# A change to a kernel

A Trainium2 kernel in Tile for eight cores. Each change is traced through the code before it is run; then its result is given, and at the end why.

## The inputs

From the reference program:

~~~python
kernel_name = 'mk_adaln_attn_ffn_d1_seqx_r8_fb44ea'
~~~

The reference program's inputs, by name, type and shape, before any split over the cores:

~~~text
x: bfloat16 [64, 32, 512]
cond_128: bfloat16 [64, 128]
fside_S_0: bfloat16 [32]
L0_cond_W0: bfloat16 [128, 128]
L0_cond_b0: bfloat16 [128]
L0_cond_W1: bfloat16 [128, 128]
L0_cond_b1: bfloat16 [128]
L0_cond_W2: bfloat16 [128, 8]
L0_cond_b2: bfloat16 [8]
L0_cond_weight: bfloat16 [8, 32, 32, 1]
L0_cond_bias_k: bfloat16 [8, 32]
L0_attn_Wq: bfloat16 [512, 512]
L0_attn_Wkv: bfloat16 [512, 32]
L0_attn_Wo: bfloat16 [512, 512]
L0_cond2_weight: bfloat16 [32, 8, 9]
L0_cond2_c_weight: bfloat16 [32, 128]
L0_ffn_W_org: bfloat16 [512, 512]
L0_ffn_lora_down: bfloat16 [8, 512, 64]
L0_ffn_lora_up: bfloat16 [8, 64, 512]
L0_ffn_lora_keys: bfloat16 [8, 128]
L0_ffn_Wq: bfloat16 [128, 512]
~~~

## The kernel

This version passes the check below. Lines that stand in the diff are not repeated here, as marked.

~~~python
import ml_dtypes
import numpy as np
import concourse.bass as bass
from concourse import mybir
from concourse.libnrt import PhysicalAddress, logical_to_physical_core_id
from concourse.replica_groups import get_dma_mask_from_physical
BF = mybir.dt.bfloat16
FP = mybir.dt.float32
HF = mybir.dt.float16
ACTF = mybir.ActivationFunctionType
ALU = mybir.AluOpType
AX = mybir.AxisListType
ET = mybir.EngineType
def input_shard_spec():
    return {
        "x": (("core_a", "core_b", "hbm"), None, None),
        "cond_128": (("core_a", "core_b", "hbm"), None),
# ... lines 18 to 31 stand in the diff
    slopes = np.array([(2.0 ** (-0.25)) ** (i + 1) for i in range(32)], np.float32)
    q = np.arange(32)
    rel = (q[None, :] - q[:, None]).astype(np.float32)
    bias = slopes[None, :, None] * rel[:, None, :]
# ... lines 36 to 53 stand in the diff
    ):
        def sbt(name, shape, dt=BF):
            return sb.tile(shape, dt, name=name, tag=name)
        def ps(t, shape=(128, 512), dt=FP):
            return pp.tile(list(shape), dt, name=f"w{t}", tag=f"w{t}", bufs=2)
        def ps2(t):
            return pp.tile([128, 1024], FP, name=f"S{t}", tag=f"S{t}", bufs=1)
        def bc(ap, dim, n):
            a = ap.unsqueeze(dim)
# ... lines 63 to 182 stand in the diff
                    cs_ = slice(c * 128, (c + 1) * 128)
                    t_.matmul(pcT[:, cs_], lhsT=x[t][:, cs_], rhs=aggT[t][:].rearrange("p b o -> p (b o)"),
# ... lines 185 to 191 stand in the diff
                pkv = ps(t)
                for c in range(4):
                    t_.matmul(pkv[:, 0:128], lhsT=WkR[:, c, :], rhs=cT[:, c, :],
# ... lines 195 to 276 stand in the diff
                yT = sbt(f"yT{t}", [128, 4, 128])
                py = ps2(t)
                for c in range(4):
                    for tt in range(-1, 9):
                        for r in range(2):
                            rs = slice(64 * r, 64 * r + 64)
                            o = py[:, 512 * r + 66 * c:512 * r + 66 * c + 66]
                            if tt < 0:
                                t_.matmul(o, lhsT=ones[rs, :], rhs=dctx[t][rs, :], start=True, stop=False)
                            else:
                                t_.matmul(o, lhsT=xp[t][rs, c + tt:c + tt + 509:4], rhs=Wc[rs, tt, :],
                                          start=False, stop=(tt == 8))
                for r in range(2):
                    pv = py[:, 512 * r:512 * r + 264].rearrange("p (c n) -> p c n", c=4)
                    v.tensor_copy(ysr[t][:, :, 2 * r:2 * r + 2, 0], pv[:, :, 64:66])
                    s.copy(yT[:, :, 64 * r:64 * r + 64], pv[:, :, 0:64])
                st[t]["yT"] = yT
            def stage_router(t):
                pl = ps(t)
                for c in range(4):
                    t_.matmul(pl[:, 0:8], lhsT=ysr[t][:, c].rearrange("p b o -> p (b o)"), rhs=G[:, c, :],
                              start=(c == 0), stop=(c == 3))
                rm = sbt(f"rm{t}", [128, 1], FP)
                v.tensor_reduce(rm[:], pl[:, 0:8], AX.X, ALU.max, negate=True)
                re = sbt(f"re{t}", [128, 8], FP)
                rsum = sbt(f"rsum{t}", [128, 1], FP)
                s.activation(re[:], pl[:, 0:8], ACTF.Exp, bias=rm[:], accum_out=rsum[:])
                rr = sbt(f"rr{t}", [128, 1], FP)
                v.reciprocal(rr[:], rsum[:])
                co = sbt(f"co{t}", [128, 8, 64])
                v.tensor_scalar(co[:], bc(re[:], 2, 64), rr[:], None, ALU.mult)
                st[t]["co"] = co
            def stage_h(t):
                yT = st[t]["yT"]
                ph = ps(t)
                for n in range(4):
                    for c in range(4):
                        t_.matmul(ph[:, n * 128:(n + 1) * 128],
                                  lhsT=downc[:, c, n * 128:(n + 1) * 128], rhs=yT[:, c, :],
                                  start=(c == 0), stop=(c == 3))
                st[t]["ph"] = ph
            def stage_hs(t):
                ph, co = st[t]["ph"], st[t]["co"]
                pC = ps(t)
                for c in range(4):
                    t_.matmul(pC[:, 4 * c:4 * c + 4], lhsT=co[:, 2 * c:2 * c + 2, :].rearrange("p e r -> p (e r)"),
                              rhs=ident[:, 0:128:32], start=True, stop=True)
                Cc = sbt(f"Cc{t}", [128, 16], FP)
                v.tensor_copy(Cc[:], pC[:, 0:16])
                hs = sbt(f"hs{t}", [128, 4, 128])
                v.tensor_tensor(hs[:].rearrange("p c (b n) -> p (c b) n", b=4),
                                ph[:].rearrange("p (cb n) -> p cb n", n=32), bc(Cc[:], 2, 32), ALU.mult)
                st[t]["hs"] = hs
            def stage_base(t):
                yT = st[t]["yT"]
                po = ps2(t)
                for c in range(4):
                    t_.matmul(po[:, 0:512], lhsT=yT[:, c, :], rhs=WoT[:, c, :], start=(c == 0), stop=False)
# ... lines 335 to 423 stand in the diff
            stage_base(0)
# ... lines 425 to 439 stand in the diff
~~~

## The check

Each version is built for the chip and then run in the instruction-level simulator with its race detector on. The run must end, and the outputs must be finite and agree with the reference within bounds. A version can fail by a data race, a semaphore race, a deadlock, NaN or inf, wrong values, a read of memory that it has not written, or a refusal by the build. The simulator fills memory that was never written with NaN and refuses most reads of bytes that still belong to an earlier tile. Tile gives a tile its slot at its first write; tiles of one tag take their slots in the order in which the code first writes them, while other ready work may be reordered; a deadlock over slots is found when the kernel is built.

## Change 1, to the kernel above

~~~diff
--- before.py
+++ after.py
@@ -18,14 +18,13 @@
     }
 def _const_tables():
     p = np.arange(128)
-    a = np.zeros((128, 338), np.float32)
+    a = np.zeros((128, 270), np.float32)
     a[:, 0:128] = np.eye(128)
-    a[:, 128:192] = (p[:, None] // 32) == (np.arange(64)[None, :] // 16)
-    a[:, 192:196] = (p[:, None] // 32) == np.arange(4)[None, :]
-    a[:, 196:204] = 0.25 * ((p[:, None] // 16) == np.arange(8)[None, :])
-    a[:, 204:208] = ((p[:, None] % 32) // 8) == np.arange(4)[None, :]
-    a[:, 208:210] = ((p[:, None] // 32) % 2) == np.arange(2)[None, :]
-    a[:, 210:338] = (p[:, None] % 32) == (p[None, :] % 32)
+    a[:, 128:132] = (p[:, None] // 32) == np.arange(4)[None, :]
+    a[:, 132:136] = 0.25 * (((p[:, None] // 16) % 4) == np.arange(4)[None, :])
+    a[:, 136:140] = ((p[:, None] % 32) // 8) == np.arange(4)[None, :]
+    a[:, 140:142] = ((p[:, None] // 32) % 2) == np.arange(2)[None, :]
+    a[:, 142:270] = (p[:, None] % 32) == (p[None, :] % 32)
     sel = np.zeros((8, 256), np.float32)
     for t in range(2):
         sel[:, 128 * t:128 + 128 * t] = np.arange(8)[:, None] == (4 * t + p[None, :] // 32)
@@ -36,18 +35,40 @@
     bias = np.where((q[None, :] <= q[:, None])[:, None, :], bias, -1e30)
     hi = bias.astype(ml_dtypes.bfloat16)
     lo = np.where(bias > -1e29, bias - hi.astype(np.float32), 0.0)
-    b = np.zeros((64, 1024), np.float32)
-    b[0:32, 0:1024] = hi.astype(np.float32).reshape(32, 1024)
-    b[32:64, 0:1024] = lo.reshape(32, 1024)
-    return tuple(z.astype(ml_dtypes.bfloat16) for z in (a, b, sel))
+    b = np.zeros((128, 512), np.float32)
+    for j in range(2):
+        hs = [8 * n + 4 * j + i for n in (0, 2, 1, 3) for i in range(4)]
+        b[64 * j:64 * j + 32] = hi.astype(np.float32)[:, hs].reshape(32, 512)
+        b[64 * j + 32:64 * j + 64] = lo[:, hs].reshape(32, 512)
+    def split3(z):
+        r = []
+        for _ in range(3):
+            w = z.astype(ml_dtypes.bfloat16).astype(np.float32)
+            r.append(w)
+            z = z - w
+        return np.stack(r)
+    c = np.zeros((70, 1152), np.float32)
+    for gq in range(8):
+        h = 8 * (0, 2, 1, 3)[gq % 4] + 4 * (gq // 4) + p // 32
+        k = p % 32
+        sl = slice(128 * gq, 128 * gq + 128)
+        c[0:16, sl] = np.arange(16)[:, None] == (4 * (gq % 4) + p // 32)[None, :]
+        c[32:64, sl] = q[:, None] == k[None, :]
+        c[64:67, sl] = split3((slopes[h] * k).astype(np.float32))
+        c[67:70, sl] = split3(-slopes[h])
+    c[32:64, 1024:] = np.where(q[:, None] > (p % 32)[None, :], -1e30, 0.0)
+    c[64:67, 1024:] = 1.0
+    c[67:70, 1024:] = (p % 32)[None, :]
+    return tuple(z.astype(ml_dtypes.bfloat16) for z in (a, b, sel, c))
 def kernel(tc, ins, outs):
     nc = tc.nc
     v, s, g, t_, y_ = nc.vector, nc.scalar, nc.gpsimd, nc.tensor, nc.sync
     out = outs[0]
-    ta, tb, ts = _const_tables()
+    ta, tb, ts, tl = _const_tables()
     ca_d = nc.inline_tensor(ta, name="const_a")
     cs_d = nc.inline_tensor(ts, name="const_s")
     cb_d = nc.inline_tensor(tb, name="const_b")
+    cl_d = nc.inline_tensor(tl, name="const_l")
     with (
         tc.tile_pool(name="sb", bufs=1) as sb,
         tc.tile_pool(name="psum", bufs=1, space=bass.MemoryType.PSUM) as pp,
@@ -63,120 +84,135 @@
             sh = list(a.shape)
             sh[dim] = n
             return a.broadcast_to(sh)
-        recv = [sbt(f"recv{t}", [128, 8, 512]) for t in range(2)]
-        osb = [sbt(f"osb{t}", [128, 512]) for t in range(2)]
-        condT_b, cond = sbt("condTb", [128, 8]), sbt("cond", [8, 128])
-        W0b, W1b = sbt("W0b", [128, 128]), sbt("W1b", [128, 128])
-        W0, W1, W2 = sbt("W0", [128, 128], FP), sbt("W1", [128, 128], FP), sbt("W2", [128, 8], FP)
-        b0, b1, b2 = sbt("b0", [128, 1], FP), sbt("b1", [128, 1], FP), sbt("b2", [128, 8], FP)
-        ca, cb, csel = sbt("ca", [128, 338]), sbt("cb", [64, 1024]), sbt("csel", [8, 256])
+        recv = [sbt("recv0", [128, 8, 512])] + [sbt(f"recv1{k}", [128, 8, 256]) for k in range(2)]
+        osb = [sbt("osb0", [128, 512])] + [sbt(f"osb1{k}", [128, 256]) for k in range(2)]
+        condT, cond = sbt("condT", [128, 8]), sbt("cond", [8, 128])
+        W0, W1b, W2b = sbt("W0", [128, 128]), sbt("W1b", [128, 128]), sbt("W2b", [128, 8])
+        W1, W2 = sbt("W1", [128, 128], FP), sbt("W2", [128, 8], FP)
+        b0, b1, b2 = sbt("b0", [1, 128]), sbt("b1", [1, 128]), sbt("b2", [1, 8])
+        ca, cb, csel = sbt("ca", [128, 270]), sbt("cb", [128, 512]), sbt("csel", [8, 256])
+        cl = sbt("cl", [70, 1152])
         p32 = sbt("p32", [32, 465])
         x = [sbt(f"x{t}", [128, 512]) for t in range(2)]
         Wq, Wkv, Wo = sbt("Wq", [128, 4, 512]), sbt("Wkv", [128, 4, 32]), sbt("Wo", [128, 4, 512])
         Worg, down, up = sbt("Worg", [128, 4, 512]), sbt("down", [128, 8, 4, 64]), sbt("up", [128, 4, 512])
         Wqf, keys = sbt("Wqf", [128, 512]), sbt("keys", [8, 128])
+        ones = sbt("ones", [128, 128])
+        xp = [sbt(f"xp{t}", [128, 520]) for t in range(2)]
+        ysr = [sbt(f"ysr{t}", [128, 4, 4, 32]) for t in range(2)]
         xr = ins["x"].rearrange("(t b) s h -> t (b s) h", t=2)
-        y_.dma_start(out=condT_b[:], in_=ins["cond_128"].rearrange("b d -> d b"))
-        y_.dma_start(out=W0b[:], in_=ins["L0_cond_W0"][:, :])
+        dum = sbt("dum", [128, 1], FP)
+        v.memset(dum[:], 0.0)
+        v.memset(ones[:], 1.0)
+        s.activation(dum[:], dum[:], ACTF.Gelu)
+        y_.dma_start(out=condT[:], in_=ins["cond_128"].rearrange("b d -> d b"))
+        y_.dma_start(out=W0[:], in_=ins["L0_cond_W0"][:, :])
+        y_.dma_start(out=b0[:], in_=ins["L0_cond_b0"][:].unsqueeze(0))
         y_.dma_start(out=W1b[:], in_=ins["L0_cond_W1"][:, :])
-        s.dma_start(out=p32[:, 0:256].rearrange("o (k i) -> o k i", k=8),
-                    in_=ins["L0_cond_weight"].rearrange("k o i one -> o k (i one)"))
-        s.dma_start(out=p32[:, 256:264], in_=ins["L0_cond_bias_k"].rearrange("k o -> o k"))
-        g.dma_start(out=b0[:], in_=ins["L0_cond_b0"][:].unsqueeze(1))
-        g.dma_start(out=W2[:], in_=ins["L0_cond_W2"][:, :])
-        g.dma_start(out=b1[:], in_=ins["L0_cond_b1"][:].unsqueeze(1))
-        g.dma_start(out=b2[:], in_=ins["L0_cond_b2"][:].partition_broadcast(128))
+        y_.dma_start(out=b1[:], in_=ins["L0_cond_b1"][:].unsqueeze(0))
+        g.dma_start(out=W2b[:], in_=ins["L0_cond_W2"][:, :])
+        g.dma_start(out=b2[:], in_=ins["L0_cond_b2"][:].unsqueeze(0))
+        g.dma_start(out=p32[:, 256:264], in_=ins["L0_cond_bias_k"].rearrange("k o -> o k"))
+        y_.dma_start(out=p32[:, 0:256].rearrange("o (k i) -> o k i", k=8),
+                     in_=ins["L0_cond_weight"].rearrange("k o i one -> o k (i one)"))
         y_.dma_start(out=ca[:], in_=ca_d[:, :])
         y_.dma_start(out=x[0][:], in_=xr[0])
         y_.dma_start(out=Wkv[:], in_=ins["L0_attn_Wkv"].rearrange("(c p) n -> p c n", p=128))
+        y_.dma_start(out=x[1][:], in_=xr[1])
+        y_.dma_start(out=cb[:], in_=cb_d[:, :])
         y_.dma_start(out=Wq[:], in_=ins["L0_attn_Wq"].rearrange("(c p) n -> p c n", p=128))
-        y_.dma_start(out=x[1][:], in_=xr[1])
         g.dma_start(out=p32[:, 264:336], in_=ins["L0_cond2_weight"].rearrange("o i t -> o (i t)"))
         g.dma_start(out=p32[:, 336:464], in_=ins["L0_cond2_c_weight"][:, :])
         g.dma_start(out=p32[:, 464:465], in_=ins["fside_S_0"][:].unsqueeze(1))
-        y_.dma_start(out=cb[:], in_=cb_d[:, :])
+        g.dma_start(out=cl[:], in_=cl_d[:, :])
+        y_.dma_start(out=Worg[:], in_=ins["L0_ffn_W_org"].rearrange("(c p) n -> p c n", p=128))
         g.dma_start(out=cond[:], in_=ins["cond_128"][:, :])
         g.dma_start(out=csel[:], in_=cs_d[:, :])
         g.dma_start(out=keys[:], in_=ins["L0_ffn_lora_keys"][:, :])
-        y_.dma_start(out=Wo[:], in_=ins["L0_attn_Wo"].rearrange("(c p) n -> p c n", p=128))
-        y_.dma_start(out=Worg[:], in_=ins["L0_ffn_W_org"].rearrange("(c p) n -> p c n", p=128))
+        wor = ins["L0_attn_Wo"].rearrange("(n m e) o -> n e m o", n=2, m=4)
+        for n in range(2):
+            y_.dma_start(out=Wo[64 * n:64 * n + 64], in_=wor[n])
+        y_.dma_start(out=Wqf[:], in_=ins["L0_ffn_Wq"][:, :])
         y_.dma_start(out=down[:].rearrange("p e c r -> p e (c r)"),
                      in_=ins["L0_ffn_lora_down"].rearrange("e (p c) r -> p e (c r)", c=4))
         y_.dma_start(out=up[:], in_=ins["L0_ffn_lora_up"].rearrange("(ch e) r o -> (e r) ch o", e=2))
-        y_.dma_start(out=Wqf[:], in_=ins["L0_ffn_Wq"][:, :])
         ident = ca[:, 0:128]
-        onesblk = ca[:, 128:192]
-        m4, m8, mg, m2 = ca[:, 192:196], ca[:, 196:204], ca[:, 204:208], ca[:, 208:210]
-        ind = ca[:, 210:338]
-        ones = sbt("ones", [128, 128])
-        g.memset(ones[:], 1.0)
-        xp = [sbt(f"xp{t}", [128, 520]) for t in range(2)]
-        ysr = [sbt(f"ysr{t}", [128, 4, 4, 32]) for t in range(2)]
-        for t in range(2):
-            g.memset(xp[t][:, 0:4], 0.0)
-            g.memset(xp[t][:, 516:520], 0.0)
-            g.memset(ysr[t][:], 0.0)
-        with tc.collective(replica_groups=[list(range(8))], shared_outs=[r[:] for r in recv], sems=2) as cc:
-            condT = sbt("condT", [128, 8], FP)
-            v.tensor_copy(condT[:], condT_b[:])
-            v.tensor_copy(W0[:], W0b[:])
+        m4, m8, mg, m2 = ca[:, 128:132], ca[:, 132:136], ca[:, 136:140], ca[:, 140:142]
+        ind = ca[:, 142:270]
+        with tc.collective(replica_groups=[list(range(8))], shared_outs=[r[:] for r in recv], sems=3) as cc:
+            p1 = ps(0)
+            t_.matmul(p1[:, 0:8], lhsT=W0[:], rhs=condT[:], start=True, stop=False)
+            t_.matmul(p1[:, 0:8], lhsT=b0[:], rhs=ones[0:1, 0:8], start=False, stop=True)
+            h1 = sbt("h1", [128, 8], FP)
+            s.activation(h1[:], p1[:, 0:8], ACTF.Gelu)
             v.tensor_copy(W1[:], W1b[:])
-            p1 = ps(0)
-            t_.matmul(p1[:, 0:8], lhsT=W0[:], rhs=condT[:], start=True, stop=True)
-            h1 = sbt("h1", [128, 8], FP)
-            s.activation(h1[:], p1[:, 0:8], ACTF.Gelu, bias=b0[:])
+            v.tensor_copy(W2[:], W2b[:])
             p2 = ps(1)
-            t_.matmul(p2[:, 0:8], lhsT=W1[:], rhs=h1[:], start=True, stop=True)
+            t_.matmul(p2[:, 0:8], lhsT=W1[:], rhs=h1[:], start=True, stop=False)
+            t_.matmul(p2[:, 0:8], lhsT=b1[:], rhs=ones[0:1, 0:8], start=False, stop=True)
             h2r = sbt("h2r", [128, 8, 32], FP)
-            s.activation(h2r[:], bc(p2[:, 0:8], 2, 32), ACTF.Gelu, bias=b1[:])
+            s.activation(h2r[:], bc(p2[:, 0:8], 2, 32), ACTF.Gelu)
+            s.activation(dum[:], dum[:], ACTF.Exp)
             p3 = ps(0)
             for t in range(2):
                 t_.matmul(p3[:, 8 * t:8 * t + 8],
                           lhsT=h2r[:, 4 * t:4 * t + 4, :].rearrange("p b o -> p (b o)"), rhs=W2[:],
-                          start=True, stop=True)
-            lg = sbt("lg", [128, 2, 8], FP)
-            v.tensor_tensor(lg[:], p3[:, 0:16].rearrange("p (t k) -> p t k", t=2), bc(b2[:], 1, 2), ALU.add)
-            lm = sbt("lm", [128, 2], FP)
-            v.tensor_reduce(lm[:], lg[:], AX.X, ALU.max)
-            v.tensor_tensor(lg[:], lg[:], bc(lm[:], 2, 8), ALU.subtract)
-            att = sbt("att", [128, 2, 8], FP)
-            s.activation(att[:], lg[:], ACTF.Exp)
-            ls = sbt("ls", [128, 2], FP)
-            v.tensor_reduce(ls[:], att[:], AX.X, ALU.add)
-            lr = sbt("lr", [128, 2], FP)
-            v.reciprocal(lr[:], ls[:])
-            v.tensor_tensor(att[:], att[:], bc(lr[:], 2, 8), ALU.mult)
+                          start=True, stop=False)
+                t_.matmul(p3[:, 8 * t:8 * t + 8], lhsT=ones[0:1, :], rhs=b2[:], start=False, stop=True)
             prep = ps(1)
             t_.matmul(prep[:, 0:264], lhsT=ind[0:32], rhs=p32[:, 0:264], start=True, stop=True)
+            lm = sbt("lm", [128, 2], FP)
+            v.tensor_reduce(lm[:], p3[:, 0:16].rearrange("p (t k) -> p t k", t=2), AX.X, ALU.max, negate=True)
+            att = sbt("att", [128, 2, 8], FP)
+            ls = sbt("ls", [128, 2], FP)
+            for t in range(2):
+                s.activation(att[:, t, :], p3[:, 8 * t:8 * t + 8], ACTF.Exp, bias=lm[:, t:t + 1],
+                             accum_out=ls[:, t:t + 1])
             prm = sbt("prm", [128, 264])
             v.tensor_copy(prm[:], prep[:, 0:264])
-            aggT, dagb = [], []
+            lr = sbt("lr", [128, 2], FP)
+            aggT, dagb, tmps = [], [], []
+            for t, e in ((0, v), (1, g)):
+                tmp = sbt(f"aggtmp{t}", [128, 8, 33], FP)
+                e.tensor_tensor(tmp[:, :, 0:32], prm[:, 0:256].rearrange("p (k i) -> p k i", k=8),
+                                bc(att[:, t, :], 2, 32), ALU.mult)
+                e.tensor_tensor(tmp[:, :, 32], prm[:, 256:264], att[:, t, :], ALU.mult)
+                tmps.append(tmp)
             for t in range(2):
-                tmp = sbt(f"aggtmp{t}", [128, 8, 33], FP)
-                v.tensor_tensor(tmp[:, :, 0:32], prm[:, 0:256].rearrange("p (k i) -> p k i", k=8),
-                                bc(att[:, t, :], 2, 32), ALU.mult)
-                v.tensor_tensor(tmp[:, :, 32], prm[:, 256:264], att[:, t, :], ALU.mult)
                 agg = sbt(f"agg{t}", [128, 33], FP)
-                v.tensor_reduce(agg[:], tmp[:].rearrange("p k i -> p i k"), AX.X, ALU.add)
+                v.tensor_reduce(agg[:], tmps[t][:].rearrange("p k i -> p i k"), AX.X, ALU.add)
+                if t == 0:
+                    v.reciprocal(lr[:], ls[:])
+                v.tensor_scalar(agg[:], agg[:], lr[:, t:t + 1], None, ALU.mult)
                 agt = sbt(f"agt{t}", [128, 32], FP)
                 v.transpose(agt[:], agg[:, 0:32])
                 ab = sbt(f"aggT{t}", [128, 4, 32], HF)
                 v.tensor_tensor(ab[:], bc(agt[:], 1, 4), bc(m4, 2, 32), ALU.mult)
                 aggT.append(ab)
                 db = sbt(f"dagb{t}", [128, 128], HF)
-                v.tensor_scalar(db[:], ident, agg[:, 32:33], None, ALU.mult)
+                s.activation(db[:], ident, ACTF.Copy, scale=agg[:, 32:33])
                 dagb.append(db)
             WkR = sbt("WkR", [128, 4, 128])
             for c in range(4):
                 g.tensor_copy(WkR[:, c, :].rearrange("p (h d) -> p h d", h=8), bc(Wkv[:, c, 0:16], 1, 8))
-            S = []
+            Rm = [[sbt(f"Rm{t}{j}", [70, 128]) for j in range(2)] for t in range(2)]
+            Vb = [sbt(f"Vb{t}", [128, 4, 68]) for t in range(2)]
             for t in range(2):
+                g.tensor_copy(Vb[t][:, :, 64:68], bc(m4, 1, 4))
+                for j in range(2):
+                    g.tensor_copy(Rm[t][j][:], cl[:, 1024:1152])
+            for t in range(2):
+                g.memset(xp[t][:, 0:4], 0.0)
+                g.memset(xp[t][:, 516:520], 0.0)
+                g.memset(ysr[t][:], 0.0)
+            S = [None, None]
+            st = [dict(), dict()]
+            def stage_sb(t):
                 sp = ps2(t)
                 for hf in range(2):
-                    t_.matmul(sp[:, hf * 512:(hf + 1) * 512], lhsT=ind[0:64],
-                              rhs=cb[:, hf * 512:(hf + 1) * 512], start=True, stop=False)
-                S.append(sp)
-            st = [dict(), dict()]
+                    t_.matmul(sp[:, hf * 512:(hf + 1) * 512], lhsT=ind[64 * hf:64 * hf + 64],
+                              rhs=cb[64 * hf:64 * hf + 64], start=True, stop=True, skip_group_check=True)
+                S[t] = sp
             def stage_a(t):
                 pcT = ps(t)
                 for c in range(4):
@@ -185,7 +221,8 @@
                               start=True, stop=False)
                     t_.matmul(pcT[:, cs_], lhsT=ones[:], rhs=dagb[t][:], start=False, stop=True)
                 cT = sbt(f"cT{t}", [128, 4, 128], HF)
-                s.copy(cT[:].rearrange("p c n -> p (c n)"), pcT[:])
+                s.copy(cT[:, 0:2].rearrange("p c n -> p (c n)"), pcT[:, 0:256])
+                v.tensor_copy(cT[:, 2:4].rearrange("p c n -> p (c n)"), pcT[:, 256:512])
                 st[t]["cT"] = cT
             def stage_kv(t):
                 cT = st[t]["cT"]
@@ -195,82 +232,95 @@
                               start=(c == 0), stop=(c == 3))
                 for c in range(4):
                     t_.matmul(pkv[:, 128:144], lhsT=cT[:, c, :], rhs=Wkv[:, c, 16:32], start=(c == 0), stop=(c == 3))
-                kR = sbt(f"kR{t}", [128, 128], HF)
-                v.tensor_copy(kR[:], pkv[:, 0:128])
+                Kb = sbt(f"Kb{t}", [128, 4, 4, 32], HF)
+                v.tensor_tensor(Kb[:], bc(pkv[:, 0:128].rearrange("p (b k) -> p b k", b=4), 2, 4),
+                                bc(bc(m8, 1, 4), 3, 32), ALU.mult)
                 Ve = sbt(f"Ve{t}", [128, 4, 16], HF)
                 v.tensor_tensor(Ve[:], bc(pkv[:, 128:144], 1, 4), bc(m4, 2, 16), ALU.mult)
-                Kb = sbt(f"Kb{t}", [128, 8, 128], HF)
-                g.tensor_tensor(Kb[:], bc(kR[:], 1, 8), bc(m8, 2, 128), ALU.mult)
                 st[t].update(Ve=Ve, Kb=Kb)
             def stage_q(t):
                 cT = st[t]["cT"]
                 pq = ps(t)
-                for n in range(4):
+                for i, n in enumerate((0, 2, 1, 3)):
                     for c in range(4):
-                        t_.matmul(pq[:, n * 128:(n + 1) * 128], lhsT=Wq[:, c, n * 128:(n + 1) * 128],
+                        t_.matmul(pq[:, i * 128:(i + 1) * 128], lhsT=Wq[:, c, n * 128:(n + 1) * 128],
                                   rhs=cT[:, c, :], start=(c == 0), stop=(c == 3))
                 qT = sbt(f"qT{t}", [128, 4, 128], HF)
                 s.copy(qT[:].rearrange("p c n -> p (c n)"), pq[:])
+                st[t].update(qT=qT)
+            def stage_v(t):
                 pv = ps(t)
                 t_.matmul(pv[:, 0:64], lhsT=ind, rhs=st[t]["Ve"][:].rearrange("p b d -> p (b d)"), start=True, stop=True)
-                Vb = sbt(f"Vb{t}", [128, 4, 4, 16])
-                v.tensor_tensor(Vb[:], bc(pv[:, 0:64].rearrange("p (b d) -> p b d", b=4), 2, 4),
+                v.tensor_tensor(Vb[t][:, :, 0:64].rearrange("p b (h d) -> p b h d", h=4),
+                                bc(pv[:, 0:64].rearrange("p (b d) -> p b d", b=4), 2, 4),
                                 bc(bc(m4, 1, 4), 3, 16), ALU.mult)
-                st[t].update(qT=qT, Vb=Vb)
             def stage_s(t):
                 qT, Kb = st[t]["qT"], st[t]["Kb"]
                 for n in range(4):
+                    for hf in range(2):
+                        for b in range(4):
+                            o = hf * 512 + n * 128
+                            t_.matmul(S[t][32 * b:32 * b + 32, o:o + 128],
+                                      lhsT=qT[64 * hf:64 * hf + 64, n, 32 * b:32 * b + 32],
+                                      rhs=Kb[64 * hf:64 * hf + 64, b].rearrange("p h k -> p (h k)"),
+                                      start=False, stop=True, skip_group_check=True)
+            def stage_stq(t):
+                qT, Kb = st[t]["qT"], st[t]["Kb"]
+                ST = [ps(t), ps(t)]
+                for b in range(4):
+                    for j in range(2):
+                        t_.matmul(ST[j][:].rearrange("p (n q) -> p n q", n=4)[:, :, 32 * b:32 * b + 32],
+                                  lhsT=Kb[64 * j:64 * j + 64, b].rearrange("p h k -> p (h k)"),
+                                  rhs=qT[64 * j:64 * j + 64, :, 32 * b:32 * b + 32],
+                                  start=True, stop=True, skip_group_check=True)
+                st[t]["ST"] = ST
+                st[t]["AT"] = [sbt(f"AT{t}{j}", [128, 4, 128]) for j in range(2)]
+            def stage_max(t, j):
+                mx = sbt(f"mx{t}{j}", [128, 16])
+                s3 = S[t][:].rearrange("p (h k) -> p h k", h=32)
+                with nc.allow_low_precision("row max rounded to bf16"):
+                    v.tensor_reduce(mx[:], s3[:, 16 * j:16 * j + 16], AX.X, ALU.max, negate=True)
+                st[t][f"mx{j}"] = mx
+            def stage_mt(t, j):
+                mx = st[t][f"mx{j}"]
+                pm = S[t][:, 512 * j:512 * j + 64].bitcast(BF)
+                t_.transpose(pm[0:16, 0:128], mx[:], ident)
+                s.copy(Rm[t][j][0:16, :], pm[0:16, 0:128])
+            def stage_exp(t, j):
+                ST, AT = st[t]["ST"][j], st[t]["AT"][j]
+                for k in range(4):
+                    gq = 4 * j + k
+                    t_.matmul(ST[:, 128 * k:128 * k + 128], lhsT=cl[:, 128 * gq:128 * gq + 128], rhs=Rm[t][j][:],
+                              start=False, stop=True, skip_group_check=True)
+                s.activation(AT[:].rearrange("p g n -> p (g n)"), ST[:], ACTF.Exp)
+            def stage_av(t, j):
+                AT = st[t]["AT"][j]
+                if j == 0:
+                    st[t]["pO"] = ps2(t)
+                    st[t]["oT"] = sbt(f"oT{t}", [128, 4, 128])
+                pO = st[t]["pO"]
+                for k in range(4):
                     for b in range(4):
-                        t_.matmul(S[t][32 * b:32 * b + 32, n * 256:(n + 1) * 256],
-                                  lhsT=qT[:, n, 32 * b:32 * b + 32], rhs=Kb[:, :, 32 * b:32 * b + 32],
-                                  start=False, stop=(n % 2 == 1))
-                mx = sbt(f"mx{t}", [128, 32])
-                s3 = S[t][:].rearrange("p (h k) -> p h k", h=32)
-                for hf in range(2):
-                    with nc.allow_low_precision("row max rounded to bf16"):
-                        v.tensor_reduce(mx[:, 16 * hf:16 * hf + 16], s3[:, 16 * hf:16 * hf + 16], AX.X, ALU.max, negate=True)
-                st[t]["mx"] = mx
-            def stage_exp(t):
-                mx = st[t]["mx"]
-                A = sbt(f"A{t}", [128, 1024])
-                for hf in range(2):
-                    t_.matmul(S[t][:, 512 * hf:512 * hf + 512], lhsT=ident, rhs=bc(mx[:, 16 * hf:16 * hf + 16], 2, 32),
-                              start=False, stop=True, skip_group_check=True)
-                    s.activation(A[:, 512 * hf:512 * hf + 512], S[t][:, 512 * hf:512 * hf + 512], ACTF.Exp)
-                st[t]["A"] = A
-            def stage_tr(t):
-                A = st[t]["A"]
-                pa = ps(t, (128, 1024), BF)
-                AT = sbt(f"AT{t}", [128, 8, 128])
-                for hf in range(2):
-                    for gq in range(4 * hf, 4 * hf + 4):
-                        t_.transpose(pa[:, gq * 128:(gq + 1) * 128], A[:, gq * 128:(gq + 1) * 128], ident)
-                    v.tensor_copy(AT[:, 4 * hf:4 * hf + 4].rearrange("p g n -> p (g n)"), pa[:, 512 * hf:512 * hf + 512])
-                st[t]["AT"] = AT
-            def stage_av(t):
-                AT, Vb = st[t]["AT"], st[t]["Vb"]
-                pd = ps2(t)
-                pD, pO = pd[:, 0:512], pd[:, 512:1024]
-                for gq in range(8):
-                    hf, ch = gq % 2, gq // 2
-                    t_.matmul(pD[64 * hf:64 * hf + 64, ch * 128:(ch + 1) * 128], lhsT=onesblk, rhs=AT[:, gq, :],
-                              start=True, stop=True, skip_group_check=True)
-                for b in range(4):
-                    for gq in range(8):
-                        hf, ch = gq % 2, gq // 2
-                        t_.matmul(pO[64 * hf:64 * hf + 64, ch * 128 + 32 * b:ch * 128 + 32 * b + 32],
-                                  lhsT=Vb[:, b].rearrange("p h d -> p (h d)"), rhs=AT[:, gq, 32 * b:32 * b + 32],
+                        t_.matmul(pO[32 * b:32 * b + 32, 512 * j + 68 * k:512 * j + 68 * k + 68],
+                                  lhsT=AT[:, k, 32 * b:32 * b + 32], rhs=Vb[t][:, b, :],
                                   start=True, stop=True, skip_group_check=True)
-                rD = sbt(f"rD{t}", [128, 512], FP)
-                s.activation(rD[:], pD, ACTF.Ln)
-                s.activation(rD[:], rD[:], ACTF.Exp, scale=-1.0)
-                oT = sbt(f"oT{t}", [128, 4, 128])
-                v.tensor_tensor(oT[:].rearrange("p c n -> p (c n)"), pO, rD[:], ALU.mult)
-                st[t]["oT"] = oT
+                po = pO[:, 512 * j:512 * j + 272].rearrange("p (g n) -> p g n", g=4)
+                rD = sbt(f"rD{t}{j}", [128, 4, 4], FP)
+                v.reciprocal(rD[:], po[:, :, 64:68])
+                on = sbt(f"on{t}{j}", [128, 256])
+                v.tensor_tensor(on[:].rearrange("p (g h d) -> p g h d", g=4, h=4),
+                                po[:, :, 0:64].rearrange("p g (h d) -> p g h d", h=4), bc(rD[:], 3, 16), ALU.mult)
+                st[t][f"on{j}"] = on
+            def stage_ot(t, j):
+                on, oT = st[t][f"on{j}"], st[t]["oT"]
+                pt = ps(t, (128, 1024), BF)
+                for k in range(2):
+                    t_.transpose(pt[:, 128 * k:128 * k + 128], on[:, 128 * k:128 * k + 128], ident)
+                s.copy(oT[:, j::2], pt[:, 0:256].rearrange("p (c n) -> p c n", c=2))
             def stage_o(t):
                 oT = st[t]["oT"]
                 px = ps(t)
-                for c in range(4):
+                for c in (0, 2, 1, 3):
                     t_.matmul(px[:], lhsT=oT[:, c, :], rhs=Wo[:, c, :], start=(c == 0), stop=(c == 3))
                 v.tensor_tensor(xp[t][:, 4:516], px[:], x[t][:], ALU.add)
             def stage_conv(t):
@@ -335,89 +385,125 @@
                 st[t]["po"] = po
             def stage_out(t):
                 po, hs = st[t]["po"], st[t]["hs"]
-                for c in range(4):
-                    t_.matmul(po[:, 0:512], lhsT=hs[:, c, :], rhs=up[:, c, :], start=False, stop=(c == 3))
-                v.tensor_tensor(osb[t][:], po[:, 0:512], xp[t][:, 4:516], ALU.add)
+                pieces = [(0, 0, 512)] if t == 0 else [(1, 0, 256), (2, 256, 512)]
+                for k, lo_, hi_ in pieces:
+                    for c in range(4):
+                        t_.matmul(po[:, lo_:hi_], lhsT=hs[:, c, :], rhs=up[:, c, lo_:hi_], start=False, stop=(c == 3),
+                                  skip_group_check=True)
+                    v.tensor_tensor(osb[k][:], po[:, lo_:hi_], xp[t][:, 4 + lo_:4 + hi_], ALU.add)
+            def send(pieces, first):
                 for arm in tc.SwitchCoreId([ET.Pool], n=128):
                     r = arm.logical % 8
                     root = logical_to_physical_core_id(arm.logical - r, arm.pa.node_id)
                     rpa = PhysicalAddress.from_phys(root)
-                    if r != 0:
-                        cc.remote_dma(recv[t][:, r], osb[t][:], pid=rpa.pnc, routing_id=rpa.rid,
-                                      dma_engine_mask=get_dma_mask_from_physical(arm.pa.phys, root),
-                                      remote_sem=cc.sems[t])
-                    else:
-                        if t == 0:
-                            cc.wait_entry_barrier(synchronizes=[])
-                        tot = sum(
-                            bin(get_dma_mask_from_physical(
-                                logical_to_physical_core_id(arm.logical + k, arm.pa.node_id), arm.pa.phys)).count("1")
-                            for k in range(1, 8))
-                        cc.wait_inc(cc.sems[t], tot, acquire=[recv[t][:]])
-            stage_a(0)
-            stage_a(1)
-            stage_kv(0)
-            stage_q(0)
-            stage_s(0)
-            stage_kv(1)
-            stage_q(1)
-            stage_exp(0)
-            stage_s(1)
-            stage_tr(0)
-            stage_exp(1)
-            prep2 = ps(1)
-            t_.matmul(prep2[:, 0:201], lhsT=ind[0:32], rhs=p32[:, 264:465], start=True, stop=True)
-            prm2 = sbt("prm2", [128, 201])
-            s.copy(prm2[:], prep2[:, 0:201])
-            E = sbt("convE", [128, 9, 4, 8])
-            wv = prm2[:, 0:72].rearrange("p (i t) -> p t i", i=8)
-            v.tensor_tensor(E[:], bc(wv, 2, 4), bc(bc(mg, 1, 9), 3, 8), ALU.mult)
-            ETr = sbt("convET", [128, 9, 32])
-            v.transpose(ETr[:].rearrange("p t o -> p (t o)"), E[:].rearrange("p t a b -> p (t a b)"))
-            Wc = sbt("Wc", [128, 9, 66])
-            v.tensor_tensor(Wc[:, :, 0:64].rearrange("p t (b o) -> p t b o", b=2), bc(ETr[:], 2, 2),
-                            bc(bc(m2, 1, 9), 3, 32), ALU.mult)
-            wsum = sbt("wsum", [128, 9], FP)
-            v.tensor_reduce(wsum[:], ETr[:], AX.X, ALU.add)
-            v.tensor_tensor(Wc[:, :, 64:66], bc(wsum[:], 2, 2), bc(m2, 1, 9), ALU.mult)
-            dctx = []
-            for t in range(2):
+                    for k in pieces:
+                        if r != 0:
+                            cc.remote_dma(recv[k][:, r], osb[k][:], pid=rpa.pnc, routing_id=rpa.rid,
+                                          dma_engine_mask=get_dma_mask_from_physical(arm.pa.phys, root),
+                                          remote_sem=cc.sems[k])
+                        else:
+                            if first and k == pieces[0]:
+                                cc.wait_entry_barrier(synchronizes=[])
+                            tot = sum(
+                                bin(get_dma_mask_from_physical(
+                                    logical_to_physical_core_id(arm.logical + q, arm.pa.node_id), arm.pa.phys)).count("1")
+                                for q in range(1, 8))
+                            cc.wait_inc(cc.sems[k], tot, acquire=[recv[k][:]])
+            def prep_conv():
+                prep2 = ps(1)
+                t_.matmul(prep2[:, 0:201], lhsT=ind[0:32], rhs=p32[:, 264:465], start=True, stop=True)
+                prm2 = sbt("prm2", [128, 201])
+                s.copy(prm2[:], prep2[:, 0:201])
+                E = sbt("convE", [128, 9, 4, 8])
+                wv = prm2[:, 0:72].rearrange("p (i t) -> p t i", i=8)
+                g.tensor_tensor(E[:], bc(wv, 2, 4), bc(bc(mg, 1, 9), 3, 8), ALU.mult)
+                ETr = sbt("convET", [128, 9, 32])
+                v.transpose(ETr[:].rearrange("p t o -> p (t o)"), E[:].rearrange("p t a b -> p (t a b)"))
+                Wc = sbt("Wc", [128, 9, 66])
+                g.tensor_tensor(Wc[:, :, 0:64].rearrange("p t (b o) -> p t b o", b=2), bc(ETr[:], 2, 2),
+                                bc(bc(m2, 1, 9), 3, 32), ALU.mult)
+                wsum = sbt("wsum", [128, 9], FP)
+                v.tensor_reduce(wsum[:], ETr[:], AX.X, ALU.add)
+                g.tensor_tensor(Wc[:, :, 64:66], bc(wsum[:], 2, 2), bc(m2, 1, 9), ALU.mult)
+                return prm2, Wc
+            def prep_ctx(t):
                 pr = ps(t)
                 t_.matmul(pr[:, 0:128], lhsT=csel[:, 128 * t:128 * t + 128], rhs=cond[:], start=True, stop=True)
                 cj = sbt(f"cj{t}", [128, 128], FP)
                 v.tensor_tensor(cj[:], pr[:, 0:128], prm2[:, 72:200], ALU.mult)
                 cs = sbt(f"cs{t}", [128, 1], FP)
                 v.tensor_reduce(cs[:], cj[:], AX.X, ALU.add)
-                v.tensor_tensor(cs[:], cs[:], prm2[:, 200:201], ALU.add)
+                g.tensor_tensor(cs[:], cs[:], prm2[:, 200:201], ALU.add)
                 dc = sbt(f"dctx{t}", [128, 66])
                 for r in range(2):
                     rs = slice(64 * r, 64 * r + 64)
-                    v.tensor_scalar(dc[rs, 0:64], ident[rs, rs], cs[rs], None, ALU.mult)
-                v.tensor_scalar(dc[:, 64:66], m2, cs[:], None, ALU.mult)
-                dctx.append(dc)
-            pk = ps(1)
-            t_.matmul(pk[:, 0:8], lhsT=keys[:], rhs=ident[0:8, 0:8], start=True, stop=True)
-            kT = sbt("kT", [128, 8])
-            v.tensor_copy(kT[:], pk[:, 0:8])
-            pg = ps(1)
-            for c in range(4):
-                t_.matmul(pg[:, 8 * c:8 * c + 8], lhsT=Wqf[:, c::4], rhs=kT[:], start=True, stop=True)
-            G = sbt("G", [128, 4, 8])
-            v.tensor_scalar(G[:].rearrange("p c e -> p (c e)"), pg[:, 0:32], float(1.0 / (32.0 * np.sqrt(128.0))), None, ALU.mult)
+                    g.tensor_scalar(dc[rs, 0:64], ident[rs, rs], cs[rs], None, ALU.mult)
+                g.tensor_scalar(dc[:, 64:66], m2, cs[:], None, ALU.mult)
+                return dc
+            def prep_router():
+                pk = ps(1)
+                t_.matmul(pk[:, 0:8], lhsT=keys[:], rhs=ident[0:8, 0:8], start=True, stop=True)
+                kT = sbt("kT", [128, 8])
+                s.copy(kT[:], pk[:, 0:8])
+                pg = ps(1)
+                for c in range(4):
+                    t_.matmul(pg[:, 8 * c:8 * c + 8], lhsT=Wqf[:, c::4], rhs=kT[:], start=True, stop=True)
+                G = sbt("G", [128, 4, 8])
+                s.activation(G[:].rearrange("p c e -> p (c e)"), pg[:, 0:32], ACTF.Copy,
+                             scale=float(1.0 / (32.0 * np.sqrt(128.0))))
+                return G
+            WoT = sbt("WoT", [128, 4, 512])
+            def prep_wot(c, t, eng):
+                pw = ps(t, (128, 1024), BF)
+                for oc in range(4):
+                    t_.transpose(pw[:, oc * 128:(oc + 1) * 128], Worg[:, oc, c::4], ident)
+                eng(WoT[:, c, :], pw[:, 0:512])
+            stage_a(0)
+            stage_sb(0)
+            stage_a(1)
+            stage_kv(0)
+            stage_sb(1)
+            stage_q(0)
+            stage_kv(1)
+            stage_v(0)
+            stage_s(0)
+            stage_stq(0)
+            stage_q(1)
+            stage_max(0, 0)
+            stage_v(1)
+            stage_max(0, 1)
+            stage_mt(0, 0)
+            stage_s(1)
+            stage_exp(0, 0)
+            stage_mt(0, 1)
+            stage_stq(1)
+            stage_max(1, 0)
+            stage_exp(0, 1)
+            stage_max(1, 1)
+            stage_av(0, 0)
+            stage_mt(1, 0)
+            stage_av(0, 1)
+            stage_exp(1, 0)
+            stage_mt(1, 1)
+            stage_ot(0, 0)
+            stage_exp(1, 1)
+            stage_ot(0, 1)
+            prm2, Wc = prep_conv()
+            dctx = [prep_ctx(t) for t in range(2)]
+            stage_av(1, 0)
+            stage_o(0)
+            prep_wot(0, 0, v.tensor_copy)
+            stage_av(1, 1)
+            G = prep_router()
             downc = sbt("downc", [128, 4, 512])
             for c in range(4):
                 g.tensor_copy(downc[:, c, :].rearrange("p (e r) -> p e r", e=8), down[:, :, c, :])
-            WoT = sbt("WoT", [128, 4, 512])
-            for c in range(4):
-                pw = ps(c % 2, (128, 1024), BF)
-                for oc in range(4):
-                    t_.transpose(pw[:, oc * 128:(oc + 1) * 128], Worg[:, oc, c::4], ident)
-                s.copy(WoT[:, c, :], pw[:, 0:512])
-            stage_av(0)
-            stage_tr(1)
-            stage_o(0)
-            stage_av(1)
+            stage_ot(1, 0)
+            prep_wot(1, 0, s.copy)
+            stage_ot(1, 1)
             stage_conv(0)
+            prep_wot(2, 0, s.copy)
+            prep_wot(3, 0, s.copy)
             stage_o(1)
             stage_router(0)
             stage_h(0)
@@ -425,15 +511,16 @@
             stage_conv(1)
             stage_hs(0)
             stage_out(0)
+            send([0], True)
             stage_router(1)
             stage_h(1)
             stage_base(1)
             stage_hs(1)
             stage_out(1)
+            send([1, 2], False)
         o4 = out.rearrange("(r t b) s h -> t (b s) r h", r=8, t=2)
-        for t in range(2):
-            for arm in tc.SwitchCoreId([ET.SP], n=128):
-                if arm.logical % 8 == 0:
-                    y_.dma_start(out=o4[t][:, 0], in_=osb[t][:])
-                    y_.dma_start(out=o4[t][:, 1:4], in_=recv[t][:, 1:4])
-                    y_.dma_start(out=o4[t][:, 4:8], in_=recv[t][:, 4:8])
+        for arm in tc.SwitchCoreId([ET.SP], n=128):
+            if arm.logical % 8 == 0:
+                for k, t, lo_, hi_ in ((0, 0, 0, 512), (1, 1, 0, 256), (2, 1, 256, 512)):
+                    y_.dma_start(out=o4[t][:, 0, lo_:hi_], in_=osb[k][:])
+                    y_.dma_start(out=o4[t][:, 1:8, lo_:hi_], in_=recv[k][:, 1:8])
~~~

### Trace

1. Hunks in order.
- Constants: `a` shrinks to 270 columns, `b` becomes (128, 512), and a new `c` (70, 1152) is added.
- Set-up: `recv`/`osb` go to three pieces, the condition biases become K=1 matmuls, and softmax normalisation moves after `agg`.
- `Rm`, `Vb` and the memsets are set up on `g`; `stage_sb` seeds `S{t}`.
- `stage_a` and `stage_kv` get a split copy and a 4-head `Kb`. `stage_q` reorders its chunks, and `stage_v` is split off.
- `stage_s` uses K=64; `stage_stq`, `stage_max`, `stage_mt` and `stage_exp` compute transposed scores in two `w{t}` banks.
- `stage_av` uses 68-column groups; `stage_ot` and `stage_o` transpose and project with a permuted `Wo`.
- `stage_out` and `send` use three pieces and `sems=3`. The preps become functions, the stages are reordered, and the output DMAs follow three pieces.

2. Constants. Do the slices agree? `ident` is 0:128, `m4` 128:132, `m8` 132:136, `mg` 136:140, `m2` 140:142 and `ind` 142:270, all matching the table. `m8` now tests `(p//16) % 4`, so one 64-row half holds four heads. The list `hs` orders columns by chunk 0,2,1,3, as `enumerate((0, 2, 1, 3))` does in `stage_q`. For gq=5, `c` gives h = 8·2+4+i, which is chunk position 1, half 1. They agree.

3. Condition network. `b0` is [1,128], used as `lhsT` with `ones[0:1, 0:8]`; K=1 on both sides. `p3` has two groups in one bank; t=1's start clears bits after t=0's group is complete, and nothing adds to t=0 later. `ls` is filled by both `accum_out` writes before `v.reciprocal(lr[:], ls[:])` in the code. GpSimd's `tmp` inputs are `prm` and `att`, both in SBUF. This closes.

4. Does tag `w0` run out? Its tiles are p1, p3, pcT, pkv, pq, pv, ST[0], ST[1], two `pt`, pr, px, pw and on. Both slots are held by ST until `stage_exp(0, 0)` and `stage_exp(0, 1)`; the next `w0` writer, `stage_ot(0, 0)`, follows both. For `w1`, `prep2` follows both exps of t=1. `S0`: sp is last read by `stage_mt(0, 1)`, before `stage_av(0, 0)`. `S1`: `stage_mt(1, 1)` precedes `stage_av(1, 0)`. No slot cycle appears; the banks are 4+4=8.

5. Row tiles. `stage_s` uses rows 64·hf and writes bank hf; `stage_stq` uses rows 64·j and writes ST[j]. Can different row tiles meet in one bank? Each bank gets one half's tile, so the Trainium skill's PSUM rule on row tiles is kept.

6. `stage_sb` and `stage_s`. `start=True` covers 512 columns on all quadrants, setting every bit of the bank. `stage_s` then writes with `start=False`: first hf=0,n=0,b=0 at partitions 0–31, columns 0–127; last hf=1,n=3,b=3 at partitions 96–127, columns 896–1023. All of them add. `S` holds bias plus scores, and `mx` is right.

7. `stage_mt`. `pm` is 64 fp32 columns viewed as 128 bf16; the transpose output is [16,128], unit step and even count. It overwrites scores already reduced, since its input is `mx`. Rows 16:70 of `Rm` come from `cl[:, 1024:1152]`, which the DMA fills. Closed.

8. `stage_stq`, by hand for j=0. Output is columns 128n+32b..+32 for n=0..3, partitions 0–127, with `start=True`.
- b=0: bits of the bank cleared; columns 0–31, 128–159, 256–287 and 384–415 are written and set.
- b=1: `start=True` again on the same tile, therefore the same 2 KiB bank and the same four quadrants. The bank's bits clear again, including b=0's columns; the data stays. Columns 32–63 and so on are set.
- b=3, last: only columns 96–127, 224–255, 352–383 and 480–511 remain set.

Is any of this undone before the next use? `stage_exp` is the only later writer of ST[j].

9. `stage_exp`, k=0: `t_.matmul(ST[:, 128 * k:128 * k + 128], ..., start=False, ...)`. Columns 96–127 have the bit set and add. Columns 0–95 have it clear, so they are overwritten. The Trainium skill's page "PSUM — Partial Sum Buffer" says `first_mm` clears the whole bank on the written quadrants, and that a later matmul without it overwrites where the bit is clear, with no error. `skip_group_check=True` does not alter the bits. Same for k=3: 384–479 lost, 480–511 kept. For three of the four batch entries in each half tile the q·k term vanishes, leaving bias minus maximum.

10. Are the survivors finite? The mask row gives −1e30, so `Exp` gives 0. The diagonal has bias 0, giving exp(−max), positive and finite for moderate maxima. `rD` divides by a positive sum. Neither NaN nor a fault follows; the attention weights become a function of the ALiBi slopes alone.

11. The rest. In `stage_av`, groups of 68 columns fill 272 of a bank's 512, each complete in one matmul, so repeated starts do no harm. In `stage_ot`, chunk c=j+2kk has partition half g2 holding rows 256·g2+64c+e, and `wor` gives row 256n+64m+e, the same. `stage_out` splits its last matmuls over disjoint columns of a bank whose bits were set by `stage_base`; the second piece adds there. `send` indexes `recv`, `osb` and `sems` by 0, 1, 2, all declared; `cc.wait_entry_barrier` is met once, with piece 0.

12. Weighing. No ordering, slot or legality fault was found. The repeated `start=True` in `stage_stq` followed by `start=False` in `stage_exp` is certain on every schedule, and loses scores for batches 0–2 of each tile. The remaining uncertainty is whether the scores are large enough for the outputs to leave the bounds. The forecast is finite, wrong values.

Verdict before the run: it gives wrong values (chance of passing: 20 in 100).

### Result

The version produced NaN or inf.

~~~text
concourse.bass_interp.WorkerFailure: Worker process crashed during simulation: 1 (exit code 1), 2 (exit code 1), 3 (exit code 1), 4 (exit code 1), 5 (exit code 1), 6 (exit code 1), 7 (exit code 1), 8 (exit code 1)
Worker 1 raised bass_rust.NonfiniteError: dt.float32@w0_359_set:[[512, 128], [1, 512]]_acted has 1 nonfinite elements, 0.00152587890625%
(The other workers' errors are in this exception's `raised`, and on stderr.)
~~~

## Trying a fix

Steps 8 and 9 found it. Worker 1's `w0_359`, 128 by 512, is by size likely `ST`; one of 65536 elements is 0.00152587890625%. Without q·k, `Exp` gets bias minus the true maximum, which overflows when that maximum is very negative. Each bank needs one `start=True`, at b=0.

~~~diff
--- before.py
+++ after.py
@@ -273,5 +273,5 @@
                                   lhsT=Kb[64 * j:64 * j + 64, b].rearrange("p h k -> p (h k)"),
                                   rhs=qT[64 * j:64 * j + 64, :, 32 * b:32 * b + 32],
-                                  start=True, stop=True, skip_group_check=True)
+                                  start=(b == 0), stop=True, skip_group_check=True)
                 st[t]["ST"] = ST
                 st[t]["AT"] = [sbt(f"AT{t}{j}", [128, 4, 128]) for j in range(2)]
~~~

At b=0 the bank's bits are cleared once; b=1 to 3 find their disjoint columns clear, overwrite them and set the bits. All 512 columns then add in `stage_exp`, so exponents stay near or below zero. Each j has its own bank. No tile, slot or count changes. The head order, the mask and the permuted `Wo` agree when recounted; the remaining risk is a fault hidden in later stages or the sends. Chance of passing: 90 in 100.

The patched version stopped with an error in the simulator.

~~~text
concourse.bass_interp.WorkerFailure: Worker process crashed during simulation: 1 (exit code 1), 2 (exit code 1), 3 (exit code 1), 4 (exit code 1), 5 (exit code 1), 6 (exit code 1), 7 (exit code 1), 8 (exit code 1)
Worker 1 raised RuntimeError: Attempt to read from psum tensor S0_777 but that data is in the middle of an accumulation group.
(The other workers' errors are in this exception's `raised`, and on stderr.)
~~~

### A second try, on top of the first

The run shows that the first fault is gone: the non-finite `Exp` result no longer appears, and a fault that it hid shows. Worker 1 reads `S0_777` inside an open accumulation group. By its late number this is likely `po`, which only `stage_out`'s `v.tensor_tensor` reads. `stage_base` opens the group with `start=(c == 0), stop=False`. Before the change, `stage_out`'s unmarked matmul at c=3 closed it. The change adds `skip_group_check=True` to all of `stage_out`'s matmuls; the message indicates that a `stop` so marked leaves the group open. For t=1 two column pieces share the bank, with a read between them. A repair can close the group before the marked additions: `stop=(c == 3)` in `stage_base` serves both t and keeps the pieces.

~~~diff
--- before.py
+++ after.py
@@ -382,5 +382,5 @@
                 po = ps2(t)
                 for c in range(4):
-                    t_.matmul(po[:, 0:512], lhsT=yT[:, c, :], rhs=WoT[:, c, :], start=(c == 0), stop=False)
+                    t_.matmul(po[:, 0:512], lhsT=yT[:, c, :], rhs=WoT[:, c, :], start=(c == 0), stop=(c == 3))
                 st[t]["po"] = po
             def stage_out(t):
~~~

`stage_base` now finishes a whole group over 512 columns. A stop clears no written bits, so the `start=False` matmuls of `stage_out` still add, as the earlier kernel's `stage_exp` did after its group had closed. Neither piece starts a new group, so t=1 keeps its sums. No tile or count changes. What remains is the chance that marked matmuls with `stop=False` reopen a group, or a fault in the three-piece sends. Chance of passing: 88 in 100.

The patched version passed the check.

The run confirms both edits together; the patched version was not run on a chip. `start=(b == 0)` cures the lost scores, and the run between the tries shows the inf gone. `stop=(c == 3)` adds no order and changes only the group's mark: the simulator needed it closed before `po` is read, and the sums stay the same, so this second edit only quiets the check. The column pieces and `skip_group_check=True` stay, so nothing of the change is given up. The pass does not settle whether the different row tiles that write one `ST` bank, named below, are safe on a chip.

## Why change 1 failed

The Trainium skill's PSUM page gives the deciding rule: `start=True` clears written bits over the bank in the written quadrants, and `start=False` adds only where a bit is set. Before the change each score bank was seeded once across all its columns, and every later matmul only added. A chip would be harmed too, by the rule that page measured on trn2: the scores are lost there as well, with no hardware error.

The second fault is one of group marks. The simulator refuses a read while a group is open, and the runs indicate that a `stop` on a matmul with `skip_group_check=True` does not close it. Before the change `stage_out` closed the group with an unmarked matmul. On the chip the same page measures no effect of the flag `last_mm`, which marks a group's last matmul, so no sum depends on where the `stop` stands.

The trace in hindsight. Steps 8 and 9 found the first fault and counted it correctly. Step 10 went wrong. It called exp(−max) "positive and finite for moderate maxima" and then concluded "Neither NaN nor a fault follows", although nothing had bounded the maximum.

The intended exponent stays near or below zero only because the same scores stand beside the subtracted maximum. Once they are overwritten, that bound is gone. The mask leaves query 0 of each batch a single key, so one very negative score there suffices in batches 0 to 2, whose scores are overwritten. The code shows that inf was open; the size of the drawn scores decides between inf and finite wrong values.

Step 11 followed the written bits of `po` but not its group marks: `stage_base` leaves the group open, and the change marks all the closing matmuls of `stage_out`. Step 12 then says "No ordering, slot or legality fault was found", and the run after the first try refuted it. It also carries the error of step 10 into "The forecast is finite, wrong values".

Step 5 tested row tiles for `stage_s` and `stage_stq` but left out the 70-row matmul of `stage_exp` into the same `ST` banks. Its claim that the rule on row tiles "is kept" was therefore not shown for the `ST` banks. That matmul also stands in the patched version.

To carry over. When one PSUM bank is filled by several `start=True` matmuls and a later `start=False` matmul should add to it, track the written bits over the whole bank. If the lost term was what a subtracted row maximum bounded, expect Exp to overflow as well as give wrong values. Follow the group marks separately from the bits: where a change adds `skip_group_check=True` to the matmuls that closed a group but leaves the matmul that opens it unmarked, check that an unmarked `stop` still closes it before the read.
